# A change to a kernel

A Trainium2 kernel in raw Bass. Each change is traced through the code before it is run; then its result is given, and at the end why.

## The inputs

From the reference program:

~~~python
kernel_name = 'mk_xattn_ffn_d2_seqx_r4_9eacf6'
~~~

The reference program's inputs, by name, type and shape:

~~~text
x: float32 [8, 100, 256]
ctx_768: float32 [8, 361, 192]
mask_BxS2_bf1: bool [8, 361]
L0_xattn_Wq: float32 [256, 256]
L0_xattn_bq: float32 [256]
L0_xattn_Wk: float32 [192, 256]
L0_xattn_bk: float32 [256]
L0_xattn_Wv: float32 [192, 256]
L0_xattn_bv: float32 [256]
L0_xattn_Wo: float32 [256, 256]
L0_xattn_bo: float32 [256]
L0_ffn_Wg: float32 [256, 8]
L0_ffn_bg: float32 [8]
L0_ffn_W1: float32 [8, 256, 1024]
L0_ffn_b1: float32 [8, 1024]
L0_ffn_W2: float32 [8, 1024, 256]
L0_ffn_b2: float32 [8, 256]
L1_xattn_g_norm: float32 [256]
L1_xattn_Wq: float32 [256, 512]
L1_xattn_Wkv: float32 [192, 1024]
L1_xattn_null_kv: float32 [2, 64]
L1_xattn_q_scale: float32 [64]
L1_xattn_k_scale: float32 [64]
L1_xattn_Wo: float32 [512, 256]
L1_xattn_g_out: float32 [256]
L1_ffn_router_w: float32 [64, 256]
L1_ffn_e_bias: float32 [64]
L1_ffn_Wg: float32 [64, 256, 128]
L1_ffn_Wu: float32 [64, 256, 128]
L1_ffn_Wd: float32 [64, 128, 256]
L1_ffn_SWg: float32 [256, 256]
L1_ffn_SWu: float32 [256, 256]
L1_ffn_SWd: float32 [256, 256]
~~~

## The kernel

This version passes the check below. Parts that the changes do not touch are left out, as marked.

~~~python
import numpy as np
import concourse.bass as bass
from concourse import mybir
F32 = mybir.dt.float32
F32R = mybir.dt.float32r
I32 = mybir.dt.int32
U32 = mybir.dt.uint32
U8 = mybir.dt.uint8
ACT = mybir.ActivationFunctionType
ALU = mybir.AluOpType
AX = mybir.AxisListType
P = 128
# ... lines 13 to 18 stand in the diff
SCALE0 = 16 ** -0.5
LOOK = 3
AHEAD = 2
NPB = 4
SLOT_V = 3 * 512
def build(nc, a):
    sb = nc.alloc_sbuf_tensor
    sem = nc.alloc_semaphore
    psum = nc.alloc_psum_tensor("psum", [P, 8, 512], F32)
    x = sb("x", [NQ, B + 1, D], F32)
    ident = sb("ident", [P, P], F32)
# ... lines 30 to 36 left out
    kT_all = sb("kT_all", [P, 4 * (B + 1) * (NKV + 1)], F32)
    vals_at = nc.sbuf_base
    v_all = sb("v_all", [P, B, 3, 512], F32)
    qT_all = sb("qT_all", [P, 4 * (B + 1) * NQ], F32)
    q0_all = qT_all[:, 0:4 * B * NQ].rearrange("p (r c n) -> p r c n", r=2, c=2)
    qm_at = nc.sbuf_base
    qm = [sb(f"qm{p}", [P, 16, NQ], F32) for p in range(2)]
    vs = [sb(f"vs{p}", [P, 3, 512], F32) for p in range(2)]
    probs_at = nc.sbuf_base
    probs = sb("probs", [NQ, NPB, 2, NKV + 1], F32)
    negmax = sb("negmax", [NQ, NPB, 2], F32)
    sums = sb("sums", [NQ, 2, 16], F32)
    inv_sums = sb("inv_sums", [NQ, 16], F32)
    probsT = [sb("probsT0", [P, 3, 2 * NQ], F32)]
    probsT1_at = nc.sbuf_base
    probsT.append(sb("probsT1", [P, 3, 2 * NQ], F32))
# ... lines 53 to 59 stand in the diff
        "q (c n) -> q c n", c=2)]
    CTX0 = B + 1
    xn = sb("xn", [NQ, D], F32)
    xnT = sb("xnT", [P, 2, NQ], F32)
    headmask = sb("headmask", [P, 8], F32)
    parity = sb("parity", [P, 2], F32)
    bo0_rows = vs[0][0:NQ, 0, 0:D]
    probsT0 = [probsT[0], probsT[1], vs[1][:, :, 0:2 * NQ], vs[1][:, :, 256:256 + 2 * NQ]]
    row_top = sb("row_top", [NQ, NPB, 2], F32)
    early = sb("early", [P, (B + 1) * D], F32)
    wq0, wk0, wv0, wo0 = (early[:, k * 2 * D:(k + 1) * 2 * D].rearrange("p (c n) -> p c n", c=2) for k in range(4))
    wk0 = wk0[0:DCC]
    wv0 = wv0[0:DCC + 1]
# ... lines 73 to 81 left out
    vals_arena = v_all[:, :, :, :].rearrange("p b t n -> p (b t n)")
    def carve(arena, at, shape):
        n = int(np.prod(shape))
        view = arena[:, at[0]:at[0] + n]
        at[0] += n
        names = " ".join("abc"[:len(shape)])
        return view.rearrange(f"p ({names}) -> p {names}", **{k: v for k, v in zip("abc", shape)})
    def carve_r(name, base, at, shape):
        n = int(np.prod(shape))
        view = nc.alloc_sbuf_tensor_at(name, [P, n], F32R, offset=base + 4 * at[0])[:, :]
        at[0] += n
# ... lines 93 to 95 left out
    w1_e = [carve(vals_arena, at_v, (2, H0)) for _ in range(2)]
    w2_e = [carve(vals_arena, at_v, (HC, D)) for _ in range(2)]
# ... lines 98 to 118 left out
    route_b = sb("route_b", [P, B, E0], F32)
    counts = sb("counts", [P, B, E0], F32)
    per_expert = sb("per_expert", [P, 4, E0], F32)
    per_expert_i = sb("per_expert_i", [P, 3, E0], I32)
    block_starts = sb("block_starts", [P, MAXB], F32)
    slot_f = sb("slot_f", [NQ, B], F32)
    slot = sb("slot", [NQ, B], U32)
    zeros = sb("zeros", [P, D], F32)
    xs_dram = nc.dram_tensor("xs_dram", [(NBLK + 2) * P, D], F32, kind="Internal").ap()
    ys_dram = nc.dram_tensor("ys_dram", [NBLK * P, D], F32, kind="Internal").ap()
    HD1, SCALE1 = 64, 8.0
# ... lines 130 to 147 stand in the diff
    mask_bias = [flat(ctx_nat[p])[0:NQ, 0:NKV + 1] for p in range(2)]
    wo1 = sb("wo1", [P, 4, D], F32)
    g_norm = sb("g_norm", [NQ, D], F32)
    g_out = sb("g_out", [NQ, D], F32)
    turn = sb("turn", [NQ, NPB], F32)
    pool_turn = sb("pool_turn", [1, 1], F32)
    flt_max = sb("flt_max", [NQ, 1], F32)
    mask_u8 = sb("mask_u8", [NQ, B + 1, NKV], U8)
    null_row = sb("null_row", [P, HD1], F32)
    null_col = sb("null_col", [P, 1], F32)
    null_ss = sb("null_ss", [P, 1], F32)
# ... lines 159 to 185 left out
    stage_arena = nc.alloc_sbuf_tensor_at("stage_arena", [P, 3136], F32, offset=qm_at)[:, :]
# ... lines 187 to 193 left out
    we = [carve(vals_arena, at_v, (WALL,)) for _ in range(2)]
    we_high = [carve_r(f"we_high{p}", vals_at, at_v, (WALL,)) for p in range(2)]
    we_low = [carve_r(f"we_low{p}", vals_at, at_v, (WALL,)) for p in range(2)]
    h1T = carve(vals_arena, at_v, (B * NQ,))
    h1_high = [carve_r(f"h1_high{p}", vals_at, at_v, (B * NQ,)) for p in range(2)]
    group2 = vals_arena[0:NQ, at_v[0]:at_v[0] + 4 * B * G1 * 4].rearrange("q (k n) -> q k n", k=4)
    h1_low = [carve_r(f"h1_low{p}", vals_at, at_v, (B * NQ,)) for p in range(2)]
    coef = carve(vals_arena, at_v, (B, E1))[0:NQ]
    work2 = carve(vals_arena, at_v, (B, E1))[0:NQ]
    iota64 = sb("iota64", [E1, E1], F32)
    e_col = sb("e_col", [E1, 1], F32)
    group_sum = carve(vals_arena, at_v, (B, G1))[0:NQ]
    group_kept = carve(vals_arena, at_v, (B, G1))[0:NQ]
    top8 = carve(vals_arena, at_v, (B, 8))[0:NQ]
    weight_sum = sb("weight_sum", [NQ, B], F32)
    taken = carve(vals_arena, at_v, (E1,))[0:NQ]
    used = sb("used", [E1, 4], F32)
    place = carve(vals_arena, at_v, (E1,))[0:E1]
# ... lines 212 to 221 left out
    ctx_loaded = [sem(f"ctx_loaded{p}") for p in range(2)]
    ctxT_in_psum, ctxT_ready = sem("ctxT_in_psum"), sem("ctxT_ready")
# ... lines 224 to 237 left out
    xs_loaded, ys_in_psum, ys_stored = sem("xs_loaded"), sem("ys_in_psum"), sem("ys_stored")
# ... lines 239 to 245 left out
    w1x_high, w1x_split = sem("w1x_high"), sem("w1x_split")
    ctxT_split = sem("ctxT_split")
    const1_loaded = sem("const1_loaded")
    w1x_loaded = sem("w1x_loaded")
    null_v_stored = sem("null_v_stored")
# ... lines 251 to 254 left out
    v1_in_psum = sem("v1_in_psum")
# ... lines 256 to 269 left out
    k1_in_psum = sem("k1_in_psum")
# ... lines 271 to 302 left out
    class Attn0:
        def __init__(s):
            s.kT = kT_all[:, 0:2 * B * NKV].rearrange("p (c n) -> p c n", c=2)
# ... lines 306 to 322 left out
    NK1 = NKV + 1
    class Attn1:
        def __init__(s):
# ... lines 326 to 330 left out
            s.transposed = sem("L1_transposed")
            s.probsT_ready = sem("L1_probsT_ready")
            s.attended = sem("L1_attended")
            s.out_taken = sem("L1_out_taken")
            s.tok_ready = sem("L1_tok_ready")
            s.inv_ready = sem("L1_inv_ready")
            s.normalised = sem("L1_normalised")
            s.tokT_in_psum = sem("L1_tokT_in_psum")
            s.tokT_ready = sem("L1_tokT_ready")
            s.projected = sem("L1_projected")
            s.added = sem("L1_added")
# ... lines 342 to 347 stand in the diff
    q_ps = psum[:, 7, 0:2 * NQ].rearrange("p (c n) -> p c n", c=2)
    xnT1_ps = psum[:, 7, 0:2 * NQ].rearrange("p (c n) -> p c n", c=2)
    k1_ps = psum[:, 2:5, :]
    v1_ps = [psum[:, k, :] for k in (5, 6, 5)]
    q1_ps = psum[:, 7, :]
    score_ps = [psum[:, 2 * k:2 * k + 2, :] for k in range(2)]
    pT_ps = psum[:, 4:6, :].rearrange("p a (t n) -> p (a t) n", t=2)[:, 0:3, 0:2 * NQ]
    o_ps = psum[:, 6, 0:4 * NQ].rearrange("p (g n) -> p g n", g=4)
    y_ps = psum[:, 7, :]
    rows = [P, P, TAIL]
    rows1 = [P, P, TAIL + 1]
    def sp_load0(sp):
        sp.dma_start(x[:, 1:B + 1, :], a["x"].rearrange("b q d -> q b d")).then_inc(x_loaded, 16)
        sp_ctx(sp, 0, 0)
        for dst, src in (
            (wk0[:, :, :], a["L0_xattn_Wk"].rearrange("(c p) n -> p c n", p=DCC)),
            (wv0[0:DCC, :, :], a["L0_xattn_Wv"].rearrange("(c p) n -> p c n", p=DCC)),
            (wv0[DCC:DCC + 1, 1, :], a["L0_xattn_bv"].rearrange("(o n) -> o n", o=1)),
            (bk0[:, :], a["L0_xattn_bk"].rearrange("(c p) -> p c", p=P)),
            (wq0[:, :, :], a["L0_xattn_Wq"].rearrange("(c p) n -> p c n", p=P)),
            (bq0[:, :], a["L0_xattn_bq"].rearrange("(c p) -> p c", p=P)),
        ):
            sp.dma_start(dst, src, allow_slow_non_contiguous=True).then_inc(w0_loaded, 16)
        sp_ctx(sp, 1, 1)
        for dst, src in (
            (wo0[:, :, :], a["L0_xattn_Wo"].rearrange("(c p) n -> p c n", p=P)),
            (bo0_rows, a["L0_xattn_bo"].rearrange("(o n) -> o n", o=1).broadcast_to([NQ, D])),
        ):
# ... lines 376 to 384 stand in the diff
                sp.wait_ge(ctxT_in_psum, 2 * i + p - 1)
                sp_ctx(sp, 2 * i + p, p)
        sp.wait_ge(ctxT_in_psum, B - 1)
        sp.sem_inc(ctx_loaded[0], 32)
    def pool_consts(pool):
        nc.gpsimd.memset(ident[:, :], 0.0).then_inc(consts_ready, 1)
        nc.gpsimd.memset(headmask[:, :], 1.0).then_inc(consts_ready, 1)
        nc.gpsimd.memset(eps_col[:, :], EPS).then_inc(consts_ready, 1)
        nc.gpsimd.memset(ones_row[:, :], 1.0).then_inc(consts_ready, 1)
        pool.wait_ge(consts_ready, 4)
        for p in range(2):
            nc.gpsimd.memset(ctxT0[p][DCC:DCC + 1], 1.0).then_inc(consts_ready, 1)
            pool.wait_ge(consts_ready, 5 + p)
        nc.gpsimd.affine_select(out=ident[:, :], in_=ident[:, :], compare_op=ALU.not_equal, fill=1.0, base=0,
# ... lines 399 to 430 left out
    def dve_project0(dve):
# ... lines 432 to 439 left out
        with dve.Fori(0, B) as b:
# ... lines 441 to 445 left out
            nc.vector.tensor_copy(
                v_all[:, b, 0:FULL, :].rearrange("p t (h e) -> p (t h) e", e=32)[:, :, 0:16],
                v_ps[:, 0:FULL, :].rearrange("p t (h e) -> p (t h) e", e=16)).then_inc(v_stored, 1)
            nc.vector.tensor_copy(
                v_all[0:TAIL, b, FULL, :].rearrange("p (h e) -> p h e", e=32)[:, :, 0:16],
                v_ps[0:TAIL, FULL, :].rearrange("p (h e) -> p h e", e=16)).then_inc(v_stored, 1)
    def pe_project0(pe):
        pe.wait_ge(consts_ready, N_FIRST)
        def transpose_ctx(p, loaded):
            pe.wait_ge(ctx_loaded[p], loaded)
            for c in range(2):
                for t in range(3):
                    last = nc.tensor.transpose(ctxT_ps[:, c, t * P:t * P + rows[t]],
                                               ctx_nat[p][0:rows[t], t, c * DCC:(c + 1) * DCC],
                                               ident[0:rows[t], 0:rows[t]])
# ... lines 461 to 463 left out
        with pe.Fori(0, B // 2) as i:
            for p in range(2):
                b = 2 * i + p
                pe.wait_ge(ctxT_ready, b + 1)
                for m in range(2):
                    for c in range(2):
                        last = nc.tensor.matmul(k_ps[:, m, :], wk0[:, c, m * P:(m + 1) * P], ctxT0[p][0:DCC, c, :],
# ... lines 471 to 473 left out
                for c in range(2):
                    last = nc.tensor.transpose(xnT_ps[:, c, :], xn[:, c * P:(c + 1) * P], ident[0:NQ, 0:NQ])
# ... lines 476 to 478 left out
                for t in range(3):
                    for c in range(2):
                        last = nc.tensor.matmul(v_ps[0:rows[t], t, :], ctxT0[p][0:DCC + c, c, t * P:t * P + rows[t]],
                                                wv0[0:DCC + c, c, :], start=(c == 0), stop=(c == 1))
# ... lines 483 to 489 left out
    def act_project0(act):
# ... lines 491 to 496 left out
        def take_ctx(n, p):
            act.wait_ge(ctxT_in_psum, n + 1)
            nc.scalar.activation(ctxT0[p][0:DCC], ctxT_ps, ACT.Copy).then_inc(ctxT_ready, 1)
        take_ctx(0, 0)
        with act.Fori(0, B // 2) as i:
            for p in range(2):
                b = 2 * i + p
                act.wait_ge(k_in_psum, b + 1)
                for m in range(2):
                    nc.scalar.activation(A0.kT[:, m, bass.ds(b * NKV, NKV)], k_ps[:, m, :], ACT.Identity,
# ... lines 507 to 525 left out
    def pe_attend0(pe):
        def scores(m):
# ... lines 528 to 530 left out
            for strip, r in heads:
                at = slice(32 * strip, 32 * strip + 32)
                last = nc.tensor.matmul(psum[0:NQ, strip, 0:NKV], q0_all[at, r, c, b * NQ:(b + 1) * NQ],
                                        A0.kT[at, c, b * NKV:(b + 1) * NKV], start=True, stop=True)
            last.then_inc(A0.scores_ready, 1)
        def transposes(n):
# ... lines 537 to 539 left out
            for t in range(3):
                for hh in range(2):
                    last = nc.tensor.transpose(pT_ps[0:rows[t], t, hh * NQ:(hh + 1) * NQ],
                                               probs[:, n % NPB, hh, t * P:t * P + rows[t]], ident[0:NQ, 0:NQ])
            last.then_inc(A0.transposed, 1)
        def weighted(m):
# ... lines 546 to 549 left out
            for t in range(3):
                for strip, r in heads:
                    h = head0(c, strip, r)
                    at = 32 * (h % 4)
                    last = nc.tensor.matmul(o_ps[at:at + 32, h // 4, :], v_all[0:rows[t], b, t, 32 * h:32 * h + 32],
                                            probsT0[(2 * m + strip // 2) % 4][0:rows[t], t,
# ... lines 556 to 559 left out
        def finish_transpose(b):
            pe.wait_ge(A0.out_taken, b + 1)
            for g in range(4):
                last = nc.tensor.transpose(y_ps[0:NQ, g * P:(g + 1) * P], oT[:, g, :], ident[:, :])
            last.then_inc(A0.tok_ready, 1)
        def finish_transpose_back(b):
            pe.wait_ge(A0.normalised, b + 1)
            for c in range(2):
                last = nc.tensor.transpose(y_ps[:, c * NQ:(c + 1) * NQ], o_tok[:, c * P:(c + 1) * P],
                                           ident[0:NQ, 0:NQ])
# ... lines 570 to 591 left out
    def act_attend0(act):
        def exps(n):
            act.wait_ge(A0.clamped, 2 * n + 2)
            for hh in range(2):
                row = probs[:, n % NPB, hh, 0:NKV]
                last = nc.scalar.activation(row, row, ACT.Exp, bias=negmax[:, n % NPB, hh:hh + 1])
            last.then_inc(A0.exp_done, 1)
        def take(n):
            act.wait_ge(A0.transposed, n + 1)
            nc.scalar.activation(probsT0[n % 4][:, 0:FULL, :], pT_ps[:, 0:FULL, :], ACT.Copy).then_inc(A0.probsT_ready, 1)
        def take_tail(n):
            nc.scalar.activation(probsT0[n % 4][0:TAIL, FULL, :], pT_ps[0:TAIL, FULL, :], ACT.Copy
                                 ).then_inc(A0.probsT_ready, 1)
        def finish_take(b):
            act.wait_ge(A0.attended, b + 1)
            nc.scalar.activation(oT[:, :, :], o_ps, ACT.Copy).then_inc(A0.out_taken, 1)
        def finish_takeT(b):
            act.wait_ge(A0.tokT_in_psum, b + 1)
            nc.scalar.activation(o_tokT[:, 0:2, :], y_ps[:, 0:2 * NQ].rearrange("p (c n) -> p c n", c=2), ACT.Copy
# ... lines 611 to 629 left out
    def pool_attend0(pool):
        for n in range(2 * M0):
# ... lines 632 to 634 left out
            pair = probs[:, n % NPB, :, 0:NKV]
            nc.gpsimd.tensor_scalar(pair, pair, CLAMP, -CLAMP, ALU.min, ALU.max).then_inc(A0.clamped, 1)
    def dve_attend0(dve):
        def clip(n):
# ... lines 639 to 641 left out
            for hh in range(2):
                last = nc.vector.tensor_scalar(probs[:, n % NPB, hh, 0:NKV], psum[0:NQ, n % 2 * 2 + hh, 0:NKV], -CLAMP, None,
                                               ALU.max, ALU.max, accum_out=row_top[:, n % NPB, hh:hh + 1])
            last.then_inc(A0.clipped, 1)
        def take_tail(n):
            dve.wait_ge(A0.transposed, n + 1)
            nc.vector.tensor_copy(probsT0[n % 4][0:TAIL, FULL, :], pT_ps[0:TAIL, FULL, :]).then_inc(A0.probsT_ready, 1)
# ... lines 649 to 678 left out
    xnT_all_ps = [psum[:, k, 0:4 * NQ].rearrange("p (b c n) -> p b c n", b=2, c=2) for k in range(4)]
    logits_ps = psum[0:NQ, 4, 0:B * E0].rearrange("p (b e) -> p b e", b=B)
    ranks_ps = psum[0:NQ, 5, 0:B * E0].rearrange("p (b e) -> p b e", b=B)
    totals_ps = psum[:, 6, 0:B * E0].rearrange("p (b e) -> p b e", b=B)
    xsT_ps = psum[:, 0, 0:2 * P].rearrange("p (c n) -> p c n", c=2)
    b1_ps = psum[:, 1, 0:E0 * HC]
    hid_ps = [psum[:, 2 + k, :].rearrange("p (m n) -> p m n", m=4) for k in range(2)]
    ys_ps = psum[:, 6, 0:D]
# ... lines 687 to 765 left out
        before = route_a[:, :].rearrange("p (b e k) -> p b e k", b=B, e=E0)
# ... lines 767 to 776 left out
    def act_gate(act):
        act.wait_ge(ln_stats, 2 * B)
        nc.scalar.activation(std[:, B - 1:B], mv[:, B - 1:B, 1], ACT.Sqrt, bias=eps_col[0:NQ, :]).then_inc(ln_std, 1)
        for k in range(B // 2):
            act.wait_ge(xnT_in_psum, B + 2 * k + 2)
            nc.scalar.activation(xnT0[:, :, 2 * k * NQ:2 * (k + 1) * NQ].rearrange("p c (b n) -> p b c n", b=2),
                                 xnT_all_ps[k], ACT.Copy).then_inc(xnT_ready, 2)
        act.wait_ge(g_centred, 1)
        nc.scalar.activation(logits[:, :, :], logits[:, :, :], ACT.Exp).then_inc(g_exp, 1)
    def pe_gate(pe):
        pe.wait_ge(gate_loaded, 32)
        pe.wait_ge(A0.added, B)
        for b in range(B):
            pe.wait_ge(xn_ready, B + b + 1)
            for c in range(2):
                last = nc.tensor.transpose(xnT_all_ps[b // 2][:, b % 2, c, :], xn_all[:, b, c * P:(c + 1) * P],
                                           ident[0:NQ, 0:NQ])
# ... lines 794 to 811 left out
    def split_ctx1(pool, n, p):
        pool.wait_ge(ctxT_ready, n)
        nc.gpsimd.tensor_tensor(ctxT_low[p][:, :, :], ctxT_full[:, :, :], ctxT_high[p][:, :, :].bitcast(F32), ALU.subtract
# ... lines 815 to 831 left out
    def each_block(e, run):
        def within(n):
            return nc.s_assert_within(n, 0, NBLK - 1, skip_runtime_bounds_check_because=
                                      "all experts take NBLK blocks at most")
# ... lines 836 to 847 left out
    def sp_experts(sp):
# ... lines 849 to 851 left out
        def load(e, p):
            sp.dma_start(w1_e[p], a["L0_ffn_W1"].rearrange("e (c q) h -> q (e c) h", q=P)[:, bass.ds(2 * e, 2), :]
                         ).then_inc(w1_loaded[p], 16)
            sp.dma_start(w2_e[p], a["L0_ffn_W2"].rearrange("e (m q) d -> q (e m) d", q=P)[:, bass.ds(HC * e, HC), :]
                         ).then_inc(w2_loaded[p], 16)
        def block(n, i, p, first):
            if first:
                with sp.If(i > 0 if p == 0 else i < E0 // 2 - 1):
                    sp.wait_ge(expert_begun, 2 * i + p + 1)
                    load(nc.s_assert_within(2 * i + p + 1, 1, E0 - 1, skip_runtime_bounds_check_because=
                                            "after the last expert there is none to load"), 1 - p)
            sp.wait_ge(ys_ready, n + 2)
            sp.dma_start(ys_dram[bass.ds(n * P, P), :], ys_rows).then_inc(ys_stored, 16)
        load(0, 0)
# ... lines 866 to 877 stand in the diff
            pe.wait_ge(xs_loaded, 16 * n + 16)
            for c in range(2):
                last = nc.tensor.transpose(xsT_ps[:, c, :], xs_rows[:, c * P:(c + 1) * P], ident[:, :])
            last.then_inc(rows_used, 1)
        def block(n, i, p, first):
            pe.wait_ge(xsT_ready, n + 1)
            if first:
                pe.wait_ge(w1_loaded[p], 16 * i + 16)
            for m in range(HC):
                for c in range(2):
                    last = nc.tensor.matmul(hid_ps[m // 4][:, m % 4, :], w1_e[p][:, c, m * P:(m + 1) * P],
# ... lines 889 to 901 left out
            last.then_inc(ys_in_psum, 1)
        pe.wait_ge(slots_ready, 2)
        transpose_ctx1(pe, 0, 32)
        pe.wait_ge(ctxT_split, 1)
        pe.sem_inc(ys_ready, 1)
        pe.wait_ge(biases_loaded, 32)
        nc.tensor.transpose(b1_ps, b1_rows[:, :], ident[0:E0 * HC, 0:E0 * HC]).then_inc(b1_in_psum, 1)
        take_rows(0)
        each_block(pe, block)
    def take_ctx1(act, n, p, first=False):
# ... lines 912 to 919 stand in the diff
        def block(n, i, p, first):
            if first:
                act.wait_ge(b1_ready, 2 * i + p + 2)
            for half in range(2):
                act.wait_ge(hidden_in_psum, 2 * n + half + 1)
                for m in range(4 * half, 4 * half + 4):
                    last = nc.scalar.activation(hT[:, m, :], hid_ps[half][:, m % 4, :], ACT.Silu,
                                                bias=b1_col[p][:, m:m + 1])
                last.then_inc(hidden_ready, 1)
            act.wait_ge(rows_used, n + 2)
# ... lines 930 to 958 left out
    def sp_load1(sp):
        for dst, src in (
# ... lines 961 to 963 left out
            (mask_u8[:, 0:B, :], a["mask_BxS2_bf1"].rearrange("(o b) n -> o b n", o=1).broadcast_to([NQ, B, NKV])),
            (mask_u8[:, B, :], a["mask_BxS2_bf1"][0:1, :].broadcast_to([NQ, NKV])),
            (null_row[:, :], a["L1_xattn_null_kv"][0:1, :].broadcast_to([P, HD1])),
        ):
            sp.dma_start(dst, src).then_inc(const1_loaded, 16)
        for half in range(2):
            rows64 = slice(half * HD1, (half + 1) * HD1)
            for col, src in (
                (null_col, a["L1_xattn_null_kv"][0, :]),
                (q_scale_col, a["L1_xattn_q_scale"]),
                (k_scale_col, a["L1_xattn_k_scale"]),
            ):
                sp.dma_start(col[rows64, :], src.rearrange("(d o) -> d o", o=1), allow_slow_non_contiguous=True
                             ).then_inc(const1_loaded, 16)
    N_CONST1 = 12
# ... lines 979 to 995 stand in the diff
                         a["L1_xattn_null_kv"][1:2, :].unsqueeze(1).broadcast_to([1, B, HD1])).then_inc(null_v_stored, 16)
# ... lines 997 to 1005 stand in the diff
        pool.wait_ge(consts_ready, N_CONSTS + N_MOE_CONSTS + 2)
        pool.wait_ge(const1_loaded, 16 * N_CONST1)
        nc.gpsimd.memset(flt_max[:, :], FLT_MAX).then_inc(mask_null, 1)
        nc.gpsimd.tensor_scalar(q1_scale[:, :], q1_scale[:, :], q_scale_col[:, 0:1], k_scale_col[:, 0:1], ALU.mult,
                                ALU.mult).then_inc(consts_ready, 1)
    def pool_mask_clear(pool):
        pool.wait_ge(ctxT_in_psum, CTX0 + B + 1)
        for p in range(2):
            nc.gpsimd.memset(mask_bias[p][:, NKV:NKV + 1], 0.0).then_inc(mask_null, 1)
    def act_mask_bias(act, b, p):
# ... lines 1016 to 1022 stand in the diff
        for k, (w, high, low) in enumerate(((wk1, wk1_high, wk1_low), (wv1, wv1_high, wv1_low))):
            pool.wait_ge(w1x_high, k + 1)
            nc.gpsimd.tensor_tensor(low, w, high.bitcast(F32), ALU.subtract).then_inc(w1x_split, 1)
    def dve_project1(dve):
        total = all_blocks(dve)
        dve.wait_ge(ys_stored, 16 * total + 16)
        dve.wait_ge(xs_loaded, 16 * total + 32)
        dve.wait_ge(null_norm, 2)
        mark(nc.vector.tensor_scalar(null_ss[:, :], null_ss[:, :], 1e-12, None, ALU.max))
        marked(dve)
# ... lines 1033 to 1036 left out
        nc.vector.tensor_copy(
            A1.kT.rearrange("p c (b n) -> p c b n", n=NK1)[:, :, :, NKV],
# ... lines 1039 to 1047 left out
        with dve.Fori(0, B // 2) as i:
            for p in range(2):
# ... lines 1050 to 1082 left out
                nc.vector.tensor_reduce(key_ss[:, 0:FULL, :], k_tok_full.rearrange("p t (h e) -> p t h e", e=HD1),
                                        AX.X, ALU.add).then_inc(k1_ss, 1)
                dve.wait_ge(k1_squared, 2 * b + 2)
                nc.vector.tensor_reduce(key_ss[0:TAIL, FULL, :], heads(k_tok[FULL][0:TAIL, :]), AX.X, ALU.add
                                        ).then_inc(k1_ss, 1)
                invert(key_ss[:, :, :], k1_norm, b, k1_inv)
                each = key_ss[:, :, :].unsqueeze(3).broadcast_to([P, 3, 8, HD1])
                for t in range(3):
                    nc.vector.tensor_tensor(heads(k_tok[t][0:rows[t], :]), heads(k1_ps[0:rows[t], t, :]),
                                            each[0:rows[t], t], ALU.mult).then_inc(k1_scaled, 1)
                dve.wait_ge(q1_squared, b + 1)
                nc.vector.tensor_reduce(q_ss[:, :], heads(o_tok[:, :]), AX.X, ALU.add).then_inc(q1_ss, 1)
                invert(q_ss[:, :], q1_norm, b, q1_inv)
                nc.vector.tensor_tensor(heads(o_tok[:, :]), heads(q1_ps[0:NQ, :]),
                                        q_ss[:, :].unsqueeze(2).broadcast_to([NQ, 8, HD1]), ALU.mult
# ... lines 1098 to 1124 stand in the diff
                    last = nc.tensor.transpose(xnT1_ps[:, c, :], xn[:, c * P:(c + 1) * P], ident[0:NQ, 0:NQ])
                last.then_inc(xnT_in_psum, 1)
                pe.wait_ge(xnT_ready, 2 * B + b + 1)
# ... lines 1128 to 1136 stand in the diff
                        last = nc.tensor.transpose(k1_ps[:, t, c * P:c * P + rows[t]],
                                                   k_tok[t][0:rows[t], c * P:(c + 1) * P], ident[0:rows[t], 0:rows[t]])
                    last.then_inc(kT1_in_psum, 1)
                pe.wait_ge(q1_scaled, b + 1)
                for c in range(4):
                    last = nc.tensor.transpose(q1_ps[:, c * NQ:(c + 1) * NQ], o_tok[:, c * P:(c + 1) * P],
                                               ident[0:NQ, 0:NQ])
                last.then_inc(qT1_in_psum, 1)
    def act_project1(act):
        def keep_v(b, t):
            act.wait_ge(v1_in_psum, 3 * b + t + 1)
            nc.scalar.activation(v_all[0:rows[t], b, t, :], v1_ps[t][0:rows[t], :], ACT.Copy).then_inc(v1_stored, 1)
# ... lines 1149 to 1155 left out
        with act.Fori(0, B // 2) as i:
            for p in range(2):
# ... lines 1158 to 1161 left out
                act.wait_ge(k1_in_psum, b + 1)
                nc.scalar.activation(k_tok_full, k1_ps[:, 0:FULL, :], ACT.Square).then_inc(k1_squared, 1)
                nc.scalar.activation(k_tok[FULL][0:TAIL, :], k1_ps[0:TAIL, FULL, :], ACT.Square).then_inc(k1_squared, 1)
# ... lines 1165 to 1174 left out
                for t in range(3):
                    act.wait_ge(kT1_in_psum, 3 * b + t + 1)
                    nc.scalar.activation(A1.kT[:, :, bass.ds(b * NK1 + t * P, rows[t])],
                                         k1_ps[:, t, :].rearrange("p (c n) -> p c n", c=4)[:, :, 0:rows[t]], ACT.Copy
                                         ).then_inc(kT1_stored, 1)
                act.wait_ge(qT1_in_psum, b + 1)
                nc.scalar.activation(A1.qT[:, :, bass.ds(b * NQ, NQ)],
                                     q1_ps[:, 0:4 * NQ].rearrange("p (c n) -> p c n", c=4), ACT.Copy,
# ... lines 1183 to 1185 left out
    def pe_attend1(pe):
        def scores(n):
# ... lines 1188 to 1190 left out
            for hh in range(2):
                at = slice(HD1 * hh, HD1 * hh + HD1)
                last = nc.tensor.matmul(score_ps[n % 2][0:NQ, hh, 0:NK1], A1.qT[at, s, b * NQ:(b + 1) * NQ],
                                        A1.kT[at, s, b * NK1:(b + 1) * NK1], start=True, stop=True)
            last.then_inc(A1.scores_ready, 1)
        def transposes(n):
            pe.wait_ge(A1.exp_done, n + 1)
            for t in range(3):
                for hh in range(2):
                    last = nc.tensor.transpose(pT_ps[0:rows1[t], t, hh * NQ:(hh + 1) * NQ],
                                               probs[:, n % NPB, hh, t * P:t * P + rows1[t]], ident[0:NQ, 0:NQ])
            last.then_inc(A1.transposed, 1)
        def weighted(n):
# ... lines 1204 to 1207 left out
            for t in range(3):
                for hh in range(2):
                    at = slice(HD1 * hh, HD1 * hh + HD1)
                    h = 2 * s + hh
                    last = nc.tensor.matmul(o_ps[at, s, :], v_all[0:rows1[t], b, t, HD1 * h:HD1 * h + HD1],
# ... lines 1213 to 1216 left out
        def finish_transpose(b):
# ... lines 1218 to 1220 left out
            for g in range(4):
                last = nc.tensor.transpose(y_ps[0:NQ, g * P:(g + 1) * P], oT[:, g, :], ident[:, :])
            last.then_inc(A1.tok_ready, 1)
        def finish_transpose_back(b):
            pe.wait_ge(A1.normalised, b + 1)
            for c in range(4):
                last = nc.tensor.transpose(y_ps[:, c * NQ:(c + 1) * NQ], o_tok[:, c * P:(c + 1) * P],
                                           ident[0:NQ, 0:NQ])
# ... lines 1229 to 1247 left out
    def act_attend1(act):
# ... lines 1249 to 1258 left out
        def take(n):
            act.wait_ge(A1.transposed, n + 1)
            nc.scalar.activation(probsT[n % 2][:, 0:FULL, :], pT_ps[:, 0:FULL, :], ACT.Copy)
            nc.scalar.activation(probsT[n % 2][0:rows1[2], FULL, :], pT_ps[0:rows1[2], FULL, :], ACT.Copy
                                 ).then_inc(A1.probsT_ready, 1)
        def finish_take(b):
            act.wait_ge(A1.attended, b + 1)
            nc.scalar.activation(oT[:, :, :], o_ps, ACT.Copy).then_inc(A1.out_taken, 1)
        def finish_takeT(b):
            act.wait_ge(A1.tokT_in_psum, b + 1)
            nc.scalar.activation(o_tokT[:, :, :], y_ps[:, 0:4 * NQ].rearrange("p (c n) -> p c n", c=4), ACT.Copy
# ... lines 1270 to 1366 left out
    def dve_add1(dve):
# ... lines 1368 to 1384 left out
        for k, half in enumerate(HALVES):
            dve.wait_ge(ln_std, N_STD1 + 3 + k)
            cols = slice(half[0], half[-1] + 1)
            step(dve, nc.vector.reciprocal(rstd[:, cols], std[:, cols]))
# ... lines 1389 to 1391 left out
    def act_add1(act):
        act.wait_ge(ln_stats, 5 * B)
        nc.scalar.activation(std[:, B - 1:B], mv[:, B - 1:B, 1], ACT.Sqrt, bias=eps_col[0:NQ, :]).then_inc(ln_std, 1)
        for k in range(2):
            cols = slice(k * B // 2, (k + 1) * B // 2)
            act.wait_ge(ln_stats, 5 * B + (k + 1) * B // 2)
            nc.scalar.activation(std[:, cols], mv[:, cols, 1], ACT.Sqrt, bias=eps_col[0:NQ, :]).then_inc(ln_std, 1)
    gu_ps = [psum[:, k, 0:HT] for k in range(4)]
    yT_ps = [psum[:, 4 + k, 0:HT] for k in range(4)]
    coefT_ps = [psum[0:E1, 5, 0:5 * NQ], psum[0:E1, 6, 0:(B - 5) * NQ]]
    r_logits_ps = psum[0:NQ, 4, :].rearrange("q (b e) -> q b e", b=B)
    r_wT_ps = psum[:, 6, 0:2 * E1].rearrange("p (c e) -> p c e", c=2)
    r_count_ps = psum[0:E1, 7, 0:1]
    r_before_ps = psum[0:E1, 7, 8:9]
    r_total_ps = psum[0:E1, 7, 16:17]
    r_list_ps = psum[0:1, 7, 64:64 + E1]
    sh_y_ps = [psum[0:NQ, k, :].rearrange("q (b d) -> q b d", b=2) for k in range(4)]
# ... lines 1409 to 1421 left out
    def sp_experts1(sp):
        def load(i, p):
            n = 2 * i + p
            e = sp.value_load(expert_list[0:1, bass.ds(n, 1)], min_val=0, max_val=E1 - 1)
            sp.wait_ge(we_split, 4 * i + p + 3)
            for at, name in ((0, "Wg"), (2 * H1, "Wu")):
                sp.dma_start(we[p][:, at:at + 2 * H1].rearrange("q (c h) -> q c h", c=2),
                             a["L1_ffn_" + name].rearrange("e (c q) h -> q (e c) h", q=P)[
                                 :, bass.ds(2 * e, 2), :]).then_inc(we_loaded[p], 16)
            sp.dma_start(we[p][:, WGU:WALL], a["L1_ffn_Wd"].rearrange("e q d -> (e q) d")[
                bass.ds(e * H1, H1), :]).then_inc(we_loaded[p], 16)
# ... lines 1433 to 1439 left out
        load(0, 0)
        with sp.Fori(0, E1 // (2 * PAIRS)) as o:
            with sp.If(2 * PAIRS * o < total):
                with sp.Fori(0, PAIRS) as k:
                    i = o * PAIRS + k
                    with sp.If(2 * i < total):
                        load(i, 1)
# ... lines 1447 to 1449 left out
                        load(i + 1, 0)
    def pe_gate1(pe):
        pe.wait_ge(router_loaded, 32)
        pe.wait_ge(A1.added, B)
        for c in range(2):
            last = nc.tensor.transpose(r_wT_ps[:, c, :], router_rows[:, c * P:(c + 1) * P], ident[0:E1, 0:E1])
        last.then_inc(r_wT_in_psum, 1)
        pe.wait_ge(r_wT_ready, 1)
        for b in range(B):
            pe.wait_ge(xn_ready, 3 * B + b + 1)
            for c in range(2):
                last = nc.tensor.transpose(xnT_all_ps[b // 2][:, b % 2, c, :], z_all[:, b + 1, c * P:(c + 1) * P],
                                           ident[0:NQ, 0:NQ])
# ... lines 1463 to 1469 left out
    def pe_shared(pe):
        pe.wait_ge(sh_loaded, 48)
        pe.wait_ge(xnT_ready, 4 * B)
        for m in range(2):
            for half in range(2):
                for k, w in enumerate((swg, swu)):
# ... lines 1476 to 1487 left out
        for b in range(B):
# ... lines 1489 to 1496 left out
            if b == 5:
                pe.wait_ge(route_step, 5)
                for bb in range(B):
                    at = bb % 5 * NQ
                    last = nc.tensor.transpose(coefT_ps[bb // 5][:, at:at + NQ], coef[:, bb, :], ident[0:NQ, 0:NQ])
                last.then_inc(route_sums, 1)
    def act_shared(act):
        act.wait_ge(r_wT_in_psum, 1)
        nc.scalar.activation(routerT, r_wT_ps, ACT.Copy).then_inc(r_wT_ready, 1)
        for k in range(B // 2):
            act.wait_ge(xnT_in_psum, 3 * B + 2 * k + 2)
            nc.scalar.activation(xnT_all[:, :, 2 * k * NQ:2 * (k + 1) * NQ].rearrange("p c (b n) -> p b c n", b=2),
                                 xnT_all_ps[k], ACT.Copy).then_inc(xnT_ready, 2)
        act.wait_ge(xnT_ready, 4 * B)
        nc.scalar.activation(xT_high, xnT_all, ACT.Copy).then_inc(x_high_ready, 1)
        act.wait_ge(gate_logits, 2 * B)
        nc.scalar.activation(scores1, r_logits_ps, ACT.Sigmoid).then_inc(r_scores, 1)
        for m in range(2):
            for half in range(2):
# ... lines 1516 to 1521 left out
                nc.scalar.activation(sh_u[half], gu_ps[2 * half + 1], ACT.Copy).then_inc(sh_u_taken, 1)
        act.wait_ge(sh_h_ready, 4)
        act.wait_ge(route_sums, 4)
        for k, cols in enumerate((slice(0, 5 * NQ), slice(5 * NQ, B * NQ))):
            nc.scalar.activation(coefT[:, cols], coefT_ps[k], ACT.Copy).then_inc(coefT_taken, 1)
# ... lines 1527 to 1538 left out
    def dve_route1(dve):
# ... lines 1540 to 1546 left out
        high, low = grid(0, 4), grid(1, 4)
        nc.vector.tensor_tensor(high, eights[:, :, 0:4], eights[:, :, 4:8], ALU.max)
        step(dve, nc.vector.tensor_tensor(low, eights[:, :, 0:4], eights[:, :, 4:8], ALU.min))
        for n, to in ((2, 2), (1, 0)):
            top, second = grid(to, n), grid(to + 1, n)
            below = work1.rearrange("q b e -> q (b e)")[:, 0:B * G1 * n].rearrange("q (g n) -> q g n", n=n)
            nc.vector.tensor_tensor(top, high[:, :, 0:n], high[:, :, n:2 * n], ALU.max)
            nc.vector.tensor_tensor(below, high[:, :, 0:n], high[:, :, n:2 * n], ALU.min)
            step(dve, nc.vector.tensor_tensor(second, low[:, :, 0:n], low[:, :, n:2 * n], ALU.max))
            step(dve, nc.vector.tensor_tensor(second, second, below, ALU.max))
            high, low = top, second
        step(dve, nc.vector.tensor_tensor(group_sum[:, :, :].rearrange("q b (g o) -> q (b g) o", o=1), high, low, ALU.add))
# ... lines 1559 to 1597 left out
    def pe_experts1(pe):
# ... lines 1599 to 1606 left out
        def gate_up(i, p):
            n = 2 * i + p
            pe.wait_ge(we_split, 4 * i + p + 1 + 4)
            for half in range(2):
                tok = slice(half * HT, (half + 1) * HT)
                pe.wait_ge(h1_full, 2 * n + half + 1)
                for k in range(2):
                    for c in range(2):
                        col = slice((2 * k + c) * H1, (2 * k + c + 1) * H1)
                        ps = gu_ps[2 * half + k]
                        nc.tensor.matmul(ps, we_high[p][:, col], xT_high[:, c, tok], start=(c == 0), stop=False)
                        nc.tensor.matmul(ps, we_high[p][:, col], xT_low[:, c, tok], start=False, stop=False)
                        last = nc.tensor.matmul(ps, we_low[p][:, col], xT_high[:, c, tok], start=False, stop=(c == 1))
                    last.then_inc(gu_in_psum, 1)
        def down(i, p):
            n = 2 * i + p
            pe.wait_ge(we_split, 4 * i + 2 + p + 1 + 4)
            for half in range(2):
                pe.wait_ge(h1_ready, 2 * n + half + 1 + 2)
                tok = slice(half * HT, (half + 1) * HT)
                for c in range(2):
                    col = slice(WGU + c * P, WGU + (c + 1) * P)
                    ps = yT_ps[2 * half + c]
                    nc.tensor.matmul(ps, we_low[p][:, col], h1_high[p][:, tok], start=False, stop=False)
                    nc.tensor.matmul(ps, we_high[p][:, col], h1_high[p][:, tok], start=False, stop=False)
                    last = nc.tensor.matmul(ps, we_high[p][:, col], h1_low[p][:, tok], start=False, stop=False)
# ... lines 1633 to 1646 left out
        for b in range(B):
            if b % (B // 2) == 0:
                pe.wait_ge(yT_taken, 2 * (b // (B // 2)) + 2)
            for c in range(2):
                last = nc.tensor.transpose(sh_y_ps[b // 2][:, b % 2, c * P:(c + 1) * P], sh_hT[:, c, b * NQ:(b + 1) * NQ],
                                           ident[:, :])
            if b % 2 == 1:
                last.then_inc(out_in_psum, 1)
    def act_experts1(act):
        def split_gate_up(i, p):
            act.wait_ge(we_loaded[p], 48 * i + 48)
            act.wait_ge(gu_in_psum, 4 * (2 * i + p) + 4)
            nc.scalar.activation(we_high[p][:, 0:WGU], we[p][:, 0:WGU], ACT.Copy).then_inc(we_high_ready, 1)
        def split_down(i, p):
            act.wait_ge(y1_in_psum, 4 * (2 * i + p) + 4)
            nc.scalar.activation(we_high[p][:, WGU:WALL], we[p][:, WGU:WALL], ACT.Copy).then_inc(we_high_ready, 1)
        def hidden(i, p):
# ... lines 1664 to 1668 left out
            for half in range(2):
                act.wait_ge(h1_full, 2 * n + half + 1 + 2)
                tok = slice(half * HT, (half + 1) * HT)
                nc.scalar.activation(h1_high[p][:, tok], h1T[:, tok], ACT.Copy).then_inc(h1_high_ready, 1)
# ... lines 1673 to 1686 left out
        for half in range(2):
            for c in range(2):
                act.wait_ge(experts_done, 2 * half + c + 1)
                nc.scalar.activation(sh_hT[:, c, half * HT:(half + 1) * HT], yT_ps[2 * half + c], ACT.Copy
                                     ).then_inc(yT_taken, 1)
    def pool_experts1(pool):
        def split(i, p, part, cols):
            pool.wait_ge(we_high_ready, 4 * i + 2 * part + p + 1)
            nc.gpsimd.tensor_tensor(we_low[p][:, cols], we[p][:, cols], we_high[p][:, cols].bitcast(F32), ALU.subtract
                                    ).then_inc(we_split, 1)
        def hidden(i, p):
            n = 2 * i + p
            for half in range(2):
                tok = slice(half * HT, (half + 1) * HT)
# ... lines 1701 to 1707 left out
        split(0, 0, 0, slice(0, WGU))
        total = pool.value_load(n_used[0:1, 0:1], min_val=0, max_val=E1)
        with pool.Fori(0, E1 // (2 * PAIRS)) as o:
            with pool.If(2 * PAIRS * o < total):
                with pool.Fori(0, PAIRS) as k:
                    i = o * PAIRS + k
                    with pool.If(2 * i < total):
                        split(i, 1, 0, slice(0, WGU))
                        for p in range(2):
                            split(i, p, 1, slice(WGU, WALL))
                        hidden(i, 0)
                        split(i + 1, 0, 0, slice(0, WGU))
                        hidden(i, 1)
    def dve_experts1(dve):
# ... lines 1722 to 1733 left out
        for k in range(4):
            dve.wait_ge(sh_y_in_psum, k + 1)
            two = x[:, 2 * k + 1:2 * k + 3, :]
            nc.vector.tensor_tensor(two, two, sh_y_ps[k], ALU.add).then_inc(sh_added, 1)
# ... lines 1738 to 1749 left out
        for k in range(4):
            dve.wait_ge(out_in_psum, k + 1)
            two = x[:, 2 * k + 1:2 * k + 3, :]
            nc.vector.tensor_tensor(two, two, sh_y_ps[k], ALU.add).then_inc(x_final, 1)
    with nc.Block() as block:
        @block.sync
        def _(sp):
# ... lines 1757 to 1765 left out
            for k in range(2):
                sp.wait_ge(x_final, 2 * k + 2)
                half = slice(k * B // 2, (k + 1) * B // 2)
# ... lines 1769 to 1831 left out
_INS = ["x", "ctx_768", "mask_BxS2_bf1", "L0_xattn_Wq", "L0_xattn_bq", "L0_xattn_Wk", "L0_xattn_bk", "L0_xattn_Wv",
        "L0_xattn_bv", "L0_xattn_Wo", "L0_xattn_bo", "L0_ffn_Wg", "L0_ffn_bg", "L0_ffn_W1", "L0_ffn_b1", "L0_ffn_W2",
        "L0_ffn_b2", "L1_xattn_g_norm", "L1_xattn_Wq", "L1_xattn_Wkv", "L1_xattn_null_kv", "L1_xattn_q_scale",
# ... lines 1835 to 1852 left out
~~~

## The check

Each version is built for the chip and then run in the instruction-level simulator with its race detector on. The run must end, and the outputs must be finite and agree with the reference within bounds. A version can fail by a data race, a semaphore race, a deadlock, NaN or inf, wrong values, a read of memory that it has not written, or a refusal by the build. The simulator fills memory that was never written with NaN and refuses most reads of bytes that still belong to an earlier tile.

## Change 1, to the kernel above

~~~diff
--- before.py
+++ after.py
@@ -13,6 +13,7 @@
 B, NQ, D = 8, 100, 256
 NKV, DC = 361, 192
 DCC = DC // 2
+DREST = DC - 128
 FULL, TAIL = 2, NKV - 2 * P
 EPS = 1e-5
 CLAMP = 10000.0
@@ -53,7 +54,7 @@
     oT = sb("oT", [P, 4, NQ], F32)
     o_tok = sb("o_tok", [NQ, 512], F32)
     o_tokT = sb("o_tokT", [P, 4, NQ], F32)
-    ctx_nat = [sb(f"ctx_nat{p}", [P, 3, DC], F32) for p in range(2)]
+    ctx_nat = [sb(f"ctx_nat{p}", [P, 3, 2 * P], F32) for p in range(2)]
     ctxT_at = nc.sbuf_base
     ctxT = sb("ctxT", [DCC + 1, 2, NKV], F32)
     ctxT0 = [ctxT[:, :, :], probs[0:DCC + 1].rearrange("q a b n -> q (a b n)")[:, 0:2 * NKV].rearrange(
@@ -130,18 +131,18 @@
     FLT_MAX = float(np.finfo(np.float32).max)
     flat = lambda t: t[:, :, :].rearrange("p a b -> p (a b)")
     two = lambda v: v[:, 0:1024].rearrange("p (c n) -> p c n", c=2)
-    wk1, wv1 = (two(vals_arena[:, 6 * SLOT_V + k * 1024:])[0:DCC] for k in range(2))
+    wk1, wv1 = (two(vals_arena[:, 6 * SLOT_V + k * 1024:]) for k in range(2))
     wk1_high, wk1_low, wv1_high, wv1_low = (
-        two(nc.alloc_sbuf_tensor_at(n, [DCC, 1024], F32R, offset=qm_at + 4 * 1024 * k)[:, :])
+        two(nc.alloc_sbuf_tensor_at(n, [P, 1024], F32R, offset=qm_at + 4 * 1024 * k)[:, :])
         for k, n in enumerate(("wk1_high", "wk1_low", "wv1_high", "wv1_low")))
-    ctxT_full = nc.alloc_sbuf_tensor_at("ctxT_full", [DCC, 2, NKV], F32, offset=qm_at + 4 * 1024 * 4)
+    ctxT_full = nc.alloc_sbuf_tensor_at("ctxT_full", [P, 2, NKV], F32, offset=qm_at + 4 * 1024 * 4)
     wq1 = two(early[:, :])
     k_tok_full = early[:, 1024:2048].rearrange("p (t n) -> p t n", t=2)
     k_tok = [k_tok_full[:, 0, :], k_tok_full[:, 1, :], flat(probsT[0])[:, 0:512]]
     probs_row = probs[:, :, :, :].rearrange("q a b n -> q (a b n)")
     y_tok = probs_row[:, 0:2 * D].rearrange("q (p d) -> q p d", p=2)
     y_row = probs_row[:, 2 * D:3 * D]
-    ctxT_high, ctxT_low = ([nc.alloc_sbuf_tensor_at(f"ctxT_{n}{p}", [DCC, 2, NKV], F32R, offset=at[p])
+    ctxT_high, ctxT_low = ([nc.alloc_sbuf_tensor_at(f"ctxT_{n}{p}", [P, 2, NKV], F32R, offset=at[p])
                             for p in range(2)] for n, at in (
         ("high", (ctxT_at, probs_at + 4 * (3 * D + 2 * (NKV + 3)))),
         ("low", (probs_at + 4 * 3 * D, probsT1_at))))
@@ -342,6 +343,7 @@
             s.stats_ready = sem("L1_stats_ready")
     A1 = Attn1()
     ctxT_ps = psum[0:DCC, 0:2, 0:NKV]
+    ctxT1_ps = psum[:, 0:2, 0:NKV]
     k_ps = psum[:, 2:4, 0:NKV]
     v_ps = psum[:, 4:6, :].rearrange("p a (t n) -> p (a t) n", t=2)
     xnT_ps = psum[:, 6, 0:2 * NQ].rearrange("p (c n) -> p c n", c=2)
@@ -376,9 +378,15 @@
             sp.dma_start(dst, src).then_inc(wo0_loaded, 16)
     def sp_ctx(sp, b, p):
         src = a["ctx_768"][b]
-        sp.dma_start(ctx_nat[p][:, 0:FULL, :], src[0:FULL * P, :].rearrange("(t p) d -> p t d", p=P)
+        sp.dma_start(ctx_nat[p][:, 0:FULL, 0:DC], src[0:FULL * P, :].rearrange("(t p) d -> p t d", p=P)
                      ).then_inc(ctx_loaded[p], 16)
-        sp.dma_start(ctx_nat[p][0:TAIL, FULL, :], src[FULL * P:NKV, :]).then_inc(ctx_loaded[p], 16)
+        sp.dma_start(ctx_nat[p][0:TAIL, FULL, 0:DC], src[FULL * P:NKV, :]).then_inc(ctx_loaded[p], 16)
+    def sp_ctx1(sp, b, p):
+        sp_ctx(sp, b, p)
+        src = a["ctx_768"][b][:, P:DC]
+        sp.dma_start(ctx_nat[p][:, 0:FULL, DC:2 * P], src[0:FULL * P, :].rearrange("(t p) d -> p t d", p=P)
+                     ).then_inc(ctx_loaded[p], 16)
+        sp.dma_start(ctx_nat[p][0:TAIL, FULL, DC:2 * P], src[FULL * P:NKV, :]).then_inc(ctx_loaded[p], 16)
     def sp_project0(sp):
         with sp.Fori(1, B // 2) as i:
             for p in range(2):
@@ -866,12 +874,11 @@
         load(1, 1)
         each_block(sp, block)
     def transpose_ctx1(pe, p, loaded):
-        pe.wait_ge(ctx_loaded[p], 32 * (B // 2 + 1 - p) + loaded)
-        for c in range(2):
-            for t in range(3):
-                last = nc.tensor.transpose(ctxT_ps[:, c, t * P:t * P + rows[t]],
-                                           ctx_nat[p][0:rows[t], t, c * DCC:(c + 1) * DCC],
-                                           ident[0:rows[t], 0:rows[t]])
+        pe.wait_ge(ctx_loaded[p], 32 * (B // 2 + 1 - p) + 2 * loaded)
+        for t in range(3):
+            cols = slice(t * P, t * P + rows[t])
+            nc.tensor.transpose(ctxT1_ps[:, 0, cols], ctx_nat[p][0:rows[t], t, 0:P], ident[0:rows[t], 0:rows[t]])
+            last = nc.tensor.transpose(ctxT1_ps[:, 1, cols], ctx_nat[p][0:rows[t], t, P:2 * P], ident[0:rows[t], 0:rows[t]])
         last.then_inc(ctxT_in_psum, 1)
     def pe_experts(pe):
         def take_rows(n):
@@ -912,8 +919,8 @@
         act.wait_ge(ctxT_in_psum, n)
         if not first:
             act.wait_ge(ctxT_split, n - 1 - CTX0)
-        nc.scalar.activation(ctxT_full[:, :, :], ctxT_ps, ACT.Copy)
-        nc.scalar.activation(ctxT_high[p][:, :, :], ctxT_ps, ACT.Copy).then_inc(ctxT_ready, 1)
+        nc.scalar.activation(ctxT_full[:, :, :], ctxT1_ps, ACT.Copy)
+        nc.scalar.activation(ctxT_high[p][:, :, :], ctxT1_ps, ACT.Copy).then_inc(ctxT_ready, 1)
     def act_experts(act):
         def load_rows(n):
             act.dma_start(xs_rows, xs_dram[bass.ds(n * P, P), :]).then_inc(xs_loaded, 16)
@@ -979,17 +986,14 @@
     def sp_load1_weights(sp):
         sp.wait_ge(A0.added, B)
         for p in range(2):
-            sp_ctx(sp, p, p)
-        wkv = a["L1_xattn_Wkv"].rearrange("(c p) n -> p c n", p=DCC)
-        sp.dma_start(wk1, wkv[:, :, 0:512]).then_inc(w1x_loaded, 16)
-        sp.dma_start(wv1, wkv[:, :, 512:1024]).then_inc(w1x_loaded, 16)
+            sp_ctx1(sp, p, p)
+        for w, at in ((wk1, 0), (wv1, 512)):
+            src = a["L1_xattn_Wkv"][:, at:at + 512]
+            sp.dma_start(w[:, 0, :], src[0:P, :]).then_inc(w1x_loaded, 16)
+            for k in range(2):
+                sp.dma_start(w[k * DREST:(k + 1) * DREST, 1, :], src[P:DC, :]).then_inc(w1x_loaded, 16)
         sp.dma_start(wq1, a["L1_xattn_Wq"].rearrange("(c p) n -> p c n", p=P)).then_inc(w1x_loaded, 16)
     def sp_project1(sp):
-        def load(b, p):
-            src = a["ctx_768"][b]
-            sp.dma_start(ctx_nat[p][:, 0:FULL, :], src[0:FULL * P, :].rearrange("(t p) d -> p t d", p=P)
-                         ).then_inc(ctx_loaded[p], 16)
-            sp.dma_start(ctx_nat[p][0:TAIL, FULL, :], src[FULL * P:NKV, :]).then_inc(ctx_loaded[p], 16)
         sp.wait_ge(ys_stored, 16 * all_blocks(sp) + 16)
         for h in range(8):
             sp.dma_start(v_all[TAIL:TAIL + 1, :, FULL, h * HD1:(h + 1) * HD1],
@@ -997,9 +1001,9 @@
         with sp.Fori(1, B // 2) as i:
             for p in range(2):
                 sp.wait_ge(ctxT_in_psum, CTX0 + 2 * i + p - 1)
-                sp_ctx(sp, 2 * i + p, p)
+                sp_ctx1(sp, 2 * i + p, p)
         sp.wait_ge(ctxT_in_psum, CTX0 + B - 1)
-        sp_ctx(sp, 0, 0)
+        sp_ctx1(sp, 0, 0)
     def pool_consts1(pool):
         nc.gpsimd.memset(q1_scale[:, :], -SCALE1).then_inc(consts_ready, 1)
         nc.gpsimd.memset(key_ss[:, :, :], 1.0).then_inc(consts_ready, 1)
@@ -1016,7 +1020,7 @@
         nc.scalar.activation(mask_bias[p][:, 0:NKV], mask_u8[:, b, :], ACT.Identity, bias=flt_max[:, 0:1],
                              scale=-FLT_MAX).then_inc(mask_ready, 1)
     def act_split_weights1(act):
-        act.wait_ge(w1x_loaded, 48)
+        act.wait_ge(w1x_loaded, 16 * 7)
         nc.scalar.activation(wk1_high, wk1, ACT.Copy).then_inc(w1x_high, 1)
         nc.scalar.activation(wv1_high, wv1, ACT.Copy).then_inc(w1x_high, 1)
     def pool_split_weights1(pool):
@@ -1098,27 +1102,34 @@
                                         ).then_inc(q1_scaled, 1)
     X2_STEPS = 12
     def pe_project1(pe):
-        def times(p, ps, t, high, low):
-            for c in range(2):
-                cols = slice(t * P, t * P + rows[t])
-                nc.tensor.matmul(ps, ctxT_high[p][:, c, cols], high[:, c, :], start=(c == 0), stop=False)
-                nc.tensor.matmul(ps, ctxT_high[p][:, c, cols], low[:, c, :], start=False, stop=False)
-                last = nc.tensor.matmul(ps, ctxT_low[p][:, c, cols], high[:, c, :], start=False, stop=(c == 1))
+        def first_rows(p, ps, t, high, low):
+            cols = slice(t * P, t * P + rows[t])
+            nc.tensor.matmul(ps, ctxT_high[p][:, 0, cols], high[:, 0, :], start=True, stop=False)
+            nc.tensor.matmul(ps, ctxT_high[p][:, 0, cols], low[:, 0, :], start=False, stop=False)
+            nc.tensor.matmul(ps, ctxT_low[p][:, 0, cols], high[:, 0, :], start=False, stop=False)
+        def rest_rows(p, tiles, high, low):
+            for x_part, w_part in ((ctxT_high[p], high), (ctxT_high[p], low), (ctxT_low[p], high)):
+                for k, (ps, t) in enumerate(tiles):
+                    at = slice(k * DREST, (k + 1) * DREST)
+                    last = nc.tensor.matmul(ps, x_part[at, 1, t * P:t * P + rows[t]], w_part[at, 1, :],
+                                            start=False, stop=(x_part is ctxT_low[p]))
             return last
         pe.wait_ge(w1x_split, 2)
         with pe.Fori(0, B // 2) as i:
             for p in range(2):
                 b = 2 * i + p
                 pe.wait_ge(ctxT_split, b + 1)
-                for t in range(3):
+                keys = [(k1_ps[0:rows[t], t, :], t) for t in range(3)]
+                for ps, t in keys:
                     pe.wait_ge(kT1_stored, 3 * b + t + 1)
-                    last = times(p, k1_ps[0:rows[t], t, :], t, wk1_high, wk1_low)
-                last.then_inc(k1_in_psum, 1)
-                def values(t):
-                    times(p, v1_ps[t][0:rows[t], :], t, wv1_high, wv1_low).then_inc(v1_in_psum, 1)
+                    first_rows(p, ps, t, wk1_high, wk1_low)
+                    if t == 1:
+                        rest_rows(p, keys[0:2], wk1_high, wk1_low)
+                rest_rows(p, keys[2:3], wk1_high, wk1_low).then_inc(k1_in_psum, 1)
                 pe.wait_ge(experts_taken, 1)
                 transpose_ctx1(pe, 1 - p, 32 * i + 32 * (p + 1))
-                values(0)
+                values = [(v1_ps[t][0:rows[t], :], t) for t in range(3)]
+                first_rows(p, *values[0], wv1_high, wv1_low)
                 pe.wait_ge(xn_ready, 2 * B + b + 1)
                 pe.wait_ge(qT1_stored, b + 1)
                 for c in range(2):
@@ -1128,9 +1139,11 @@
                 for c in range(2):
                     last = nc.tensor.matmul(q1_ps[0:NQ, :], xnT[:, c, :], wq1[:, c, :], start=(c == 0), stop=(c == 1))
                 last.then_inc(q1_in_psum, 1)
-                values(1)
+                first_rows(p, *values[1], wv1_high, wv1_low)
+                rest_rows(p, values[0:2], wv1_high, wv1_low).then_inc(v1_in_psum, 2)
                 pe.wait_ge(v1_stored, 3 * b + 1)
-                values(2)
+                first_rows(p, *values[2], wv1_high, wv1_low)
+                rest_rows(p, values[2:3], wv1_high, wv1_low).then_inc(v1_in_psum, 1)
                 for t in range(3):
                     pe.wait_ge(k1_scaled, 3 * b + t + 1)
                     for c in range(4):
~~~

### Trace

1. The hunks, in order:
 - `DREST` = 64.
 - `ctx_nat[p]` grows from [128,3,192] to [128,3,256].
 - `wk1`, `wv1`, their high/low halves, `ctxT_full`, `ctxT_high` and `ctxT_low` go from 96 to 128 partitions.
 - `ctxT1_ps` covers banks 0 and 1 on 128 partitions.
 - `sp_ctx` writes columns 0:192, and `sp_ctx1` adds 192:256 with two more increments of `ctx_loaded`.
 - `transpose_ctx1` waits for twice `loaded` and transposes two 128-column halves.
 - `take_ctx1` reads `ctxT1_ps`.
 - `sp_load1_weights` issues six weight DMAs plus `wq1`, and the ACT wait becomes 112.
 - `sp_project1` uses `sp_ctx1`.
 - `pe_project1` uses `first_rows` and `rest_rows`, with `v1_in_psum` raised by 2 and then by 1.

2. Is the contraction the same? Half 0 holds features 0..127. Half 1 holds columns 128:256 of `ctx_nat`: features 128..191 at partitions 0..63, and the same features again at 64..127. The weights put rows 128..191 at both halves of `w[:,1,:]`. Each token tile gets one K=128 product and one K=64 product, with high-high, high-low and low-high terms in each. The sum is 192 features once, so the arithmetic closes.

3. Is `ctx_loaded` right? Layer 0 leaves buffer 0 at 4*32 plus the explicit 32, which is 160, and buffer 1 at 128. The bases 32*(5-p) are 160 and 128. Each `sp_ctx1` adds 64.
 - First transpose: `loaded` is 32, the wait is 160+64.
 - i=0, p=0: buffer 1 waits for 128+64.
 - i=0, p=1: buffer 0 waits for 160+128, its second load.
 - i=2, p=0: buffer 1 waits for 128+192, its third load.
 - i=3, p=1: 32*3+64=160, so 160+320, the fifth load, which is `sp_ctx1(sp, 0, 0)`.
 Every wait is for the full sum, and the reload waits for `ctxT_in_psum`. This closes.

4. Are all bytes of `ctx_nat` and the PSUM view written? Columns 0:192 and 192:256 are both loaded for rows 0..127 of tiles 0 and 1 and for rows 0..104 of tile 2. The transposes fill 128 partitions and columns 0..360. The ACT copies read exactly that range. `mask_bias` needs 362 floats of the 768, and its first write waits for `CTX0 + B + 1`, after the last transpose.

5. Do the PE row tiles share a bank? `rest_rows(p, keys[0:2], ...)` alternates partitions 0..63 into bank 2 with 64..127 into bank 3. For values it alternates banks 5 and 6. The Trainium skill's PSUM page forbids different row tiles in one bank at one time; here each row tile keeps its own bank. Every bank receives `start=True` in `first_rows` before its rest terms. Tile 2 of the values reuses bank 5 only after `v1_stored` reaches 3*b+1. The start partitions 0 and 64 are legal.

6. Does delaying value tile 0 block ACT? `keep_v(b, 0)` waits for `v1_in_psum` 3*b+1, which now arrives with tile 1, after the xn transpose, `xnT_ready` and the query product. If ACT calls it before feeding those, a cycle forms. The deciding ACT lines (1149 to 1174) are left out, so this stays undecided. The totals are 3 per b: 0→2→3 at b=0, 12→14→15 at b=4, 21→23→24 at b=7.

7. Do the overlays fit? `ctxT_low0` covers `probs` floats 768..1489, and `ctxT_high1` covers 1496..2217 of 2896. `ctxT_high0` takes the bytes of `ctxT`, whose allocation reserves all partitions. The halves and `ctxT_full` at `qm_at` end at 4*1024*4+2888 = 19272 bytes, inside `qm` and `vs` (25088). The columns are those used before. The growth of `ctx_nat` is 1536 bytes per partition, small.

8. Who else writes partitions 96..127 of `wk1` and `wv1`? `vals_arena` is `v_all` flattened, with `SLOT_V` = 1536. `wk1` is floats 9216..10239 and `wv1` is 10240..11263. `v_all[:, 6, 2, :]` starts at 6*1536+2*512 = 10240, so it is exactly `wv1[:, 0, :]`. The loop in `sp_project1` writes `v_all[TAIL:TAIL + 1, :, FULL, h * HD1:(h + 1) * HD1]`, where TAIL = 361-256 = 105. Over h=0..7 and b=6 that is partition 105, floats 10240..10751. Before the change `wv1` stopped at partition 95. Now its first half includes partition 105, loaded by `sp.dma_start(w[:, 0, :], src[0:P, :])`.

9. Is that write ordered after the readers of `wv1`? SP waits only for `ys_stored` at 16*all_blocks+16. The readers are ACT (`wv1_high`, after `w1x_loaded` 112) and Pool (`tensor_tensor(low, w, ...)`, after `w1x_high`). The null-row DMAs have no wait on `w1x_high` or `w1x_split`. PE waits for `w1x_split` 2 only at the start of `pe_project1`, which does not hold SP.

10. Could the expert chain order it indirectly? `pe.wait_ge(ctxT_split, 1)` precedes `pe.sem_inc(ys_ready, 1)`, and SP waits for `ys_ready` before each store. That covers Pool's first context split. It covers the weight split only if Pool performs it earlier, or in another part of the chain. SP loads contexts before weights. The call sites of both splits are left out. No printed wait protects partition 105.

11. What happens at DMA completion? Two DMAs on SP are not ordered by the queue, as the Trainium skill's DMA page states. The `wv1` load and the null rows now also write the same bytes.

12. Weighed up: counts, layout and banks close. The ACT order in step 6 is a possible deadlock without printed support. The strongest finding is the new overlap at partition 105 of `wv1`, whose readers have no visible order against the null-value DMAs. The forecast is a data race, with doubt left because the hidden split calls could close it.

Verdict before the run: it fails with a data race (chance of passing: 40 in 100).

### Result

The version failed with a data race.

~~~text
RaceCondition: Single-core race (core 0)
WRITE(v_all) without proper synchronization with prior op READ(v_all) which is Pool instruction #178, but this WRITE is only synchronized with Pool instructions through #176. The current op is SDMA packets on HWDGE queue of SP (qSPDynamicHW) engines 0,1,2,3,4,5,6,7 (#85 on engine 0).
Prior Instruction I-925 :  PL TensorTensor wait:S[w1x_high]>=2 out=[dt.float32r@wv1_low_52_set:[[1024, 128], [1, 1024]]] in=[dt.float32@v_all_set+10240:[[12288, 128], [1, 1024]], dt.float32@wv1_high_51_set:[[1024, 128], [1, 1024]]] op=AluOpType.subtract  update:S[w1x_split]++1
Current Instruction I-391 :  SP DMACopy wait:S[ys_stored]>=R[SP_tmp_388] out=[dt.float32@v_all_set+1291264:[[12288, 1], [1536, 8], [1, 64]]] in=[dt.float32@in_L1_xattn_null_kv_dram_set+64:[[64, 1], [0, 8], [1, 64]]] queue=qSPDynamicHW mode=Copy oob_is_err=True cce_op=AluOpType.bypass single_packet=False ant_dge_precooked=False  update:S[null_v_stored]+=16
~~~

## Trying a fix

Steps 8 and 9 found this. Current I-391 starts at 1291264 = 105*12288 + 1024; its b=6 row starts at 10240, where prior I-925, Pool #178, reads `wv1`. SP is ordered only through #176. SP needs `w1x_split` 2, which also follows ACT's reads.

~~~diff
--- before.py
+++ after.py
@@ -996,4 +996,5 @@
     def sp_project1(sp):
         sp.wait_ge(ys_stored, 16 * all_blocks(sp) + 16)
+        sp.wait_ge(w1x_split, 2)
         for h in range(8):
             sp.dma_start(v_all[TAIL:TAIL + 1, :, FULL, h * HD1:(h + 1) * HD1],
~~~

Pool raises `w1x_split` to 2 after its read of `wv1`, itself after `w1x_high` 2 and the loads, so all null rows follow every reader. The loads are issued before this wait, and PE already needs the same count, so a new cycle is unlikely. The main risk is step 6: if hidden ACT code calls `keep_v(b, 0)` before feeding the query path, the delayed `v1_in_psum` gives a deadlock that the race hid. Chance of passing: 70 in 100.

The patched version passed the check.

The pass confirms that `sp.wait_ge(w1x_split, 2)` closes the reported race, and the deadlock feared from step 6 did not occur; the patched version was not run on a chip. The patch cures the fault and keeps the whole change. It gives up the overlap of all null-row DMAs with the weight split. Only the b=6 rows touch `wv1`, but each of the eight DMAs writes one of them. The first context reload of `sp_project1` is now held as well: it waits for `CTX0 + 1`, which the transpose in `pe_experts` gives before PE's own wait for `w1x_split` 2. The reloads after it already stood behind that count through PE. The statement that the loads are issued before the new wait rested on call sites that are left out; the run ended, so the wait was met.

## Why change 1 failed

The write needs a wait that covers the last reader of the same bytes; this follows from the message and the code. Before the change the partitions protected these lines: `[0:DCC]` ended `wv1` at partition 95.

The Trainium skill's overview page says engines run in parallel and synchronise only through semaphores. A chip could therefore put a null value into row 105 of `wv1` before the subtraction, making `wv1_low` wrong. How often that happens is not run.

The trace in hindsight. The forecast of a data race was right. Steps 8 and 9 decided it, and both hold. Steps 6 and 10 rested on left-out lines. The message settles step 10 for the Pool reader: the wait on `ys_stored` does not cover it. It does not name the load-against-null-row pair of step 11, and the added wait orders that pair as well. The patched version leaves the lines of step 6 as they were and its run ended, so the simulator met no cycle there.

To carry over. When an overlaid buffer is widened in partitions, recompute which reads and writes of the shared tensor now fall inside it, whatever partitions they cover. For each such access and each access of the overlay to the same bytes, where at least one of the two writes, find what orders them.
